# A change to a kernel

A Trainium2 kernel in raw Bass. Each change is traced through the code before it is run; then its result is given, and at the end why.

## The inputs

From the reference program:

~~~python
kernel_name = 'mk_gnn_resnorm_d2_gnn_r8_fd6dff'
_drawn_inputs = setup_inputs
def setup_inputs(seed: int=0):
    np.random.seed(seed)
    _w = jnp.asarray
    def _rec_inputs():
        import jax
        import jax.numpy as jnp
        _gk = jax.random.key(seed)
        x = -0.0009044 + 1 * jax.random.normal(jax.random.fold_in(_gk, 1), (12500, 16), jnp.float32)
        src = jax.random.randint(jax.random.fold_in(_gk, 2), (400000,), 0, 12500, jnp.int32)
        dst = jax.random.randint(jax.random.fold_in(_gk, 3), (400000,), 0, 12500, jnp.int32)
        _o = jnp.argsort(dst, stable=True)
        src = src[_o]
        dst = dst[_o]
        edge_attr_16 = 0.000189758 + 1.00013 * jax.random.normal(jax.random.fold_in(_gk, 11), (400000, 16), jnp.float32)
        edge_attr_2 = jax.random.uniform(jax.random.fold_in(_gk, 12), (400000, 2), jnp.float32, 0.0, 1)
        return (x, src, dst, edge_attr_16, edge_attr_2)
    x, src, dst, edge_attr_16, edge_attr_2 = _rec_inputs()
    def _L0_gnn_setup():
        import jax, jax.numpy as jnp
        import numpy as np
        N_NODES = 12500
        N_EDGES = 400000
        N_CH = 16
        DT_MIN, DT_MAX = (0.01, 2.0)
        EPS = 1e-06
        key = jax.random.key(seed)
        k1, k2, k3 = jax.random.split(key, 3)
        u = jax.random.normal(k1, (N_NODES, N_CH), dtype=jnp.float32)
        edge_index = jax.random.randint(k2, (2, N_EDGES), 0, N_NODES, dtype=jnp.int64)
        edge_attr = jax.random.uniform(k3, (N_EDGES, 2), dtype=jnp.float32)
        dt = jnp.full((1,), 0.2, dtype=jnp.float32)
        g = jnp.full((1,), 9.81, dtype=jnp.float32)
        return {'u': u, 'edge_index': edge_index, 'edge_attr': edge_attr, 'dt': dt, 'g': g}
    _L0_gnn_all = _L0_gnn_setup()
    _L0_gnn_in = {k: v for k, v in _L0_gnn_all.items() if k in ('dt', 'g')}
    del _L0_gnn_all
    def _L1_gnn_setup():
        import jax, jax.numpy as jnp
        import numpy as np
        N_NODES = 12500
        N_EDGES = 400000
        D_FEAT = 16
        key = jax.random.key(seed)
        k1, k2, k3 = jax.random.split(key, 3)
        x = jax.random.normal(k1, (N_NODES, D_FEAT), dtype=jnp.float32)
        edge_index = jax.random.randint(k2, (2, N_EDGES), 0, N_NODES, dtype=jnp.int64)
        edge_attr = jax.random.normal(k3, (N_EDGES, D_FEAT), dtype=jnp.float32)
        return {'x': x, 'edge_index': edge_index, 'edge_attr': edge_attr}
    _L1_gnn_all = _L1_gnn_setup()
    _L1_gnn_in = {k: v for k, v in _L1_gnn_all.items() if k in ()}
    del _L1_gnn_all
    return {'x': x, 'src': src, 'dst': dst, 'edge_attr_16': edge_attr_16, 'edge_attr_2': edge_attr_2, 'L0_gnn_dt': _L0_gnn_in['dt'], 'L0_gnn_g': _L0_gnn_in['g']}
def setup_inputs(seed=0):
    import zlib
    import numpy as np
    out = dict(_drawn_inputs(seed))
    spreads = {}
    factors = {}
    for name, (base, spread) in spreads.items():
        noise = np.random.default_rng([zlib.crc32(name.encode()), seed]).standard_normal(out[name].shape)
        drawn = base * np.exp(spread * noise) if base else spread * noise
        out[name] = jnp.asarray(drawn.astype(out[name].dtype))
    for name, factor in factors.items():
        out[name] = (out[name] * factor).astype(out[name].dtype)
    return out
~~~

## The kernel

This version passes the check below. Parts that the changes do not touch are left out, as marked.

~~~python
import concourse.bass as bass
from concourse import mybir
from contextlib import ExitStack
def gnn_kernel(nc, x, src, dst, edge_attr_16, edge_attr_2, dt_in, g_in, out):
    f32, bf16, f16, i32 = mybir.dt.float32, mybir.dt.bfloat16, mybir.dt.float16, mybir.dt.int32
    ALU = mybir.AluOpType
    ACT = mybir.ActivationFunctionType
    AX = mybir.AxisListType.X
    ds = bass.ds
    P = 128
    NODES, F = x.shape
    EDGES = src.shape[0]
    J = 25
    CH = P * J
    C = EDGES // CH
    assert C * CH == EDGES and C % 2 == 1 and C <= P and C >= 7
    LO = P // F
    HI = -(-NODES // LO)
    HB = -(-HI // 32) * 8
    HCOL = 4 * HB
    LASTB = HI - 3 * HB
    HOT = 3 * HB + -(-LASTB // 4) * 4
    assert 0 < LASTB <= HB and HOT <= HCOL
    WIN = 112
    PWIN = 64
    JA = 13
    PARTS = [(0, JA), (JA, J)]
    JP = 2 * JA
    ENDS = 2 * len(PARTS)
    SPL = 3
    HLV = 2
    V = 2 * F + 2
    ONE = V - 1
    PADN = NODES + 140
    XR = 125
    XC = NODES // XR
    HT = -(-HI // P)
    FULLH = NODES // LO // P
    SIXTEENS = XR // 16 * 16
    RING, LEAD = 13, 12
    assert XR == C
    assert NODES <= 1 << 14 and WIN == 16 * 7 and PWIN == 1 << 6
    FAR = 1 << 15
    EPS = 1e-5
    xparts_d = nc.dram_tensor("xparts_d", [PADN, SPL * F], bf16, kind="Internal").ap()
    rel_d = nc.dram_tensor("rel_d", [C, ENDS * P], f16, kind="Internal").ap()
# ... lines 47 to 51 left out
    with ctx:
        def sb(name, shape, dt):
            return ctx.enter_context(nc.sbuf_tensor(name, shape, dt))
        def pb(name, shape, dt):
            return ctx.enter_context(nc.psum_tensor(name, shape, dt))
        def sem(name):
            return ctx.enter_context(nc.semaphore(name))
# ... lines 59 to 71 left out
        dst_of_node = dst_hots[:, 0:J * PWIN].rearrange("p (j e) -> p j e", j=J)
        dst_far = sb("dst_far", [P, J, PWIN], bf16)
        dst_rel_mem = sb("dst_rel_mem", [P, 2, JP], f32)
        dst_rel = dst_rel_mem[:, :, 0:J]
        at_first = sb("at_first", [P, JP], f32)
        part_rel = sb("part_rel", [P, 2, J], f32)
# ... lines 78 to 81 left out
        lo_hot = sb("lo_hot", [P, J, LO], f16)
        SPREAD = J * HLV * LO * F
        spread_lo = sb("spread_lo", [P, SPREAD + J * LO * F], f16)
        lo_rows = spread_lo[:, SPREAD:].rearrange("p (j l f) -> p j l f", l=LO, f=F)
        dx = sb("dx", [P, J], f32)
        w = sb("w", [P, J], f32)
# ... lines 88 to 90 left out
        PARTW = SPL * V
        parts_mem = sb("parts_mem", [P, J * PARTW + P - PARTW], bf16)
        parts = parts_mem[:, 0:J * PARTW].rearrange("p (j k v) -> p j k v", k=SPL, v=V)
        halves = sb("halves", [P, J, HLV, F], f16)
        spread = spread_lo[:, 0:SPREAD].rearrange("p (j k l f) -> p j k l f", j=J, k=HLV, l=LO)
        fin_mem = sb("fin_mem", [P, HT * LO * V + 5 * HT * LO], f32)
        top = sb("top", [P, J], f32)
        scale = sb("scale", [P, 2, J], f32)
        unscale = sb("unscale", [P, J], f32)
        hi_hot = sb("hi_hot", [P, RING, HCOL], bf16)
        dst_sum = sb("dst_sum", [P, PADN], f32)
        col_h = sb("col_h", [P, HCOL], f16)
        col_i = sb("col_i", [P, P], i32)
        col_f = sb("col_f", [P, P], f32)
        row_i = sb("row_i", [P, 1], i32)
        row_f = sb("row_f", [P, 1], f32)
# ... lines 107 to 110 left out
        before = sb("before", [P, P], f32)
# ... lines 112 to 126 left out
        QS = 8
# ... lines 128 to 132 left out
        PER = 10
        PAY0 = P // 2
        assert PAY0 + JP * (F + 1) <= 512 and ENDS * F <= PAY0
        pay_mem = ps_w[:, PAY0:PAY0 + JP * (F + 1)].rearrange("p (j v) -> p j v", v=F + 1)
        pay = pay_mem[:, 0:J, :]
        x_dst = pay[:, :, 0:F]
        x_dst_parts = pay_mem[:, :, 0:F].rearrange("p (t j) f -> p t j f", t=2)
        x_ends = ps_w[:, 0:ENDS * F].rearrange("p (t e f) -> p t e f", t=2, e=2)
        scaled = ps_x[:, 1, 0:J * F].rearrange("p (j f) -> p j f", f=F)
        left = ps_x[:, 2, 0:J * (F + 1)].rearrange("p (j v) -> p j v", v=F + 1)
        TPB = 512 * 4 // (P * 2)
        turned = ps_x[:, :, :].rearrange("p q n -> p (q n)").bitcast(bf16).rearrange("p (j e) -> p j e", e=P)
# ... lines 145 to 148 left out
        CLEAR = (2 * XC * F, 2 * XC * F + CH)
# ... lines 150 to 184 left out
        neg_rel_ready = sem("neg_rel_ready")
        dst_far_ready = sem("dst_far_ready")
        dst_hot_ready = sem("dst_hot_ready")
        node_hot_ready = sem("node_hot_ready")
        x_dst_ready = sem("x_dst_ready")
# ... lines 190 to 194 left out
        pay_ready = sem("pay_ready")
        lo_ready = sem("lo_ready")
        lo_rows_ready = sem("lo_rows_ready")
        part0_ready = sem("part0_ready")
        left_ready = sem("left_ready")
# ... lines 200 to 234 left out
        PAIRS = (C - 3) // 2
        def bc(ap, axis, n):
            u = ap.unsqueeze(axis)
            shape = list(u.shape)
            shape[axis] = n
            return u.to_broadcast(shape)
        def later(base, g, first):
            return nc.s_assert_within(base + (g - first) * WIN, 0, NODES - 1,
                                      skip_runtime_bounds_check_because="windows are counted up to the one that holds the greatest dst")
        def further_span(eng, c, tab=more_tab):
            return nc.values_load_multi_w_load_instructions(tab[0:1, ds(c, 2)], engines=[eng.engine], min_val=0, max_val=C * (NODES // WIN + 1))[1]
        def further_in(eng, span, body):
            first, last = span
            with eng.If(last > first):
                with eng.Fori(first, last) as g:
                    body(g, first)
        HALF = LO // 2
        turned_src = ps_src[:, :, :].rearrange("p q (h m) -> p (q h) m", m=P)
        def fin_bank(h, half):
            return [ps_x[:, 0, :], ps_x[:, 1, :], ps_x[:, 2, :], ps_w][h % 2 * 2 + half]
        big = fin_mem
        NF = HT * P
        sum_f = big[:, 0:HT * LO * V].rearrange("p (h l v) -> p h l v", h=HT, l=LO)
        rest_v = hi_hot[:, :, :].rearrange("p r c -> p (r c)").bitcast(f32)
        src_t = rest_v[:, 0:HCOL]
        u_all = rest_v[:, HCOL:HCOL + NF].rearrange("p (h m) -> p h m", h=HT)
        tmp_all = rest_v[:, HCOL + NF:HCOL + 2 * NF].rearrange("p (h m) -> p h m", h=HT)
        attr = dst_hots[:, :].bitcast(f32)[:, 0:NF].rearrange("p (h m) -> p h m", h=HT)
        known = nodes_mem[:, :].bitcast(f32)[:, 0:NF].rearrange("p (h m) -> p h m", h=HT)
        stat = big[:, HT * LO * V:HT * LO * V + 5 * HT * LO]
        H2 = HT // 2
        def stats(q, i=None):
            lo, hi = {None: (0, HT), 0: (0, H2), 1: (H2, HT)}[i]
            return stat[:, q * HT * LO + lo * LO:q * HT * LO + hi * LO]
        assert H2 <= 8 and HT - H2 <= 8
        TURN_AT, PART_AT = 3, 7
        TAIL = NODES * F - FULLH * P * P
        TROW, TCOL = TAIL // P, TAIL % P
        SUM_AT, SUMS, ROWS_AT = 13, 8, 6
        FIVES = J // 5
        EARLY = 3
        LATE_AT = {2: 1, 3: 1, 8: 2}
        PIECES = {2: ["x_of_dst"], 3: ["x_in"], 5: ["diff"], 6: ["attr_left"], 7: ["pay", "lo"],
                  9: ["scale"], 10: ["scaled", "attr_parts"], 11: ["left"], 12: ["parts"], 14: ["dst_rel"], 17: ["part_rel"],
                  15: ["spread"], 16: ["spread"], 18: ["spread"], 19: ["spread"], 22: ["spread"], 23: ["spread"], 24: ["slope"]}
        FIRST_PIECES = {0: ["dst_rel", "slope"]}
        SECOND_PIECES = {0: ["attr_left", "rel2", "attr_parts", "dst_rel", "part_rel", "x_of_dst", "x_in", "lo", "diff", "pay", "scale", "scaled", "left", "parts",
                            "slope"] + ["spread"] * 6}
        FIRST_HALF = ["dst_rel", "part_rel", "slope"]
        A_STEPS, B_STEPS, W_STEPS = 2, 16, 3
        NSTEP = A_STEPS + B_STEPS + W_STEPS
        HOTS_FREE, HOTS_READY = 5, 2
        def slot(j):
            return j % RING
        @block.sync
        def _(sp):
            def part_of(rows, c, lo, hi, width):
                return rows[ds(c, 1), lo * P * width:hi * P * width].rearrange("o (p j) -> (o p) j", p=P)
            def load_src(c, b):
                for lo, hi in PARTS:
                    sp.dma_start(src_i[:, b, lo:hi], part_of(src_v, c, lo, hi, 1)).then_inc(src_loaded[b], 16)
            def load_dst(c, b):
                for lo, hi in PARTS:
                    sp.dma_start(dst_i[:, b, lo:hi], part_of(dst_v, c, lo, hi, 1)).then_inc(dst_loaded[b], 16)
            def load_a2(c, b):
                for lo, hi in PARTS:
                    sp.dma_start(a2[:, b, lo * 2:hi * 2], part_of(a2_v, c, lo, hi, 2)).then_inc(a2_loaded[b], 16)
            def load_a16(c, b):
                for lo, hi in PARTS:
                    sp.dma_start(a16[:, b, lo * F:hi * F], part_of(a16_v, c, lo, hi, F)).then_inc(a16_loaded[b], 16)
            def load_rel(c):
                sp.dma_start(rel_all[:, :, :].rearrange("p r e -> p (r e)"), rel_d[ds(c, 1), :].to_broadcast([P, ENDS * P])).then_inc(rel_loaded, 16)
            def load_window(c):
                base = sp.value_load(base_tab[0:1, ds(c, 1)], min_val=0, max_val=NODES - 1)
                sp.dma_start(xwin[0:WIN, :], xparts_d[ds(base, WIN), :]).then_inc(win_loaded, 16)
            load_src(0, 0)
            dst_rows = dst.rearrange("(c e) -> c e", e=CH)
# ... lines 312 to 328 left out
            def reload_src(n, b):
                sp.wait_ge(pay_ready if isinstance(n, int) and n == 0 else lo_ready, n + 1)
                load_src(n + 2, b)
            def reload_edges(m, b):
                sp.wait_ge(dst_rel_ready, m + 1)
                load_dst(m + 2, b)
                sp.wait_ge(x_dst_ready, m + 1)
                load_window(m + 1)
                sp.wait_ge(node_diff_ready, m + 2)
                sp.sem_inc(rel_begun, 1)
                load_rel(m + 2)
                sp.wait_ge(slope_ready, m + 1)
                load_a2(m + 2, b)
                sp.wait_ge(attr_left_ready, m + 1)
                load_a16(m + 2, b)
# ... lines 344 to 376 left out
        def _(pool):
# ... lines 378 to 381 left out
            def gather(k, b, pace=None, first=None):
                pool.wait_ge(src_loaded[b], k * 32 + 32)
                pool.sem_inc(gather_begun, 1)
                for j in range(J):
                    if pace is not None and j % GROUP == 0:
                        pool.wait_ge(hi_hot_free, pace + j)
                        pool.sem_inc(gather_begun, 1)
                    if first is not None and j % GROUP == 0 and first[j // GROUP] is not None:
                        pool.wait_ge(*first[j // GROUP])
                        pool.sem_inc(gather_begun, 1)
# ... lines 392 to 394 left out
            AHEAD, GROUP = 10, 5
# ... lines 396 to 402 left out
            nc.gpsimd.tensor_tensor(attr.rearrange("p h (l f) -> p (h l) f", f=F),
                                    sum_f.rearrange("p h l v -> p (h l) v")[:, :, F + 1:2 * F + 1],
                                    bc(stat[:, 2 * HT * LO:3 * HT * LO], 2, F), ALU.mult).then_inc(attr_ready, 1)
        @block.scalar
        def _(act):
# ... lines 408 to 412 left out
            act.wait_ge(x_loaded, 32)
            nc.scalar.copy(x_split[:, :, 0, :], x_rows.rearrange("p (n f) -> p n f", f=F)).then_inc(xpart0_ready, 1)
            act.wait_ge(xrest_ready, 1)
            nc.scalar.copy(x_split[:, :, 1, :], x_rest).then_inc(xpart1_ready, 1)
            act.wait_ge(zeros_ready, 1)
            act.dma_start(xparts_d[NODES:NODES + P, :], zeros[:, 0:SPL * F]).then_inc(xparts_stored, 16)
            act.dma_start(xparts_d[NODES + P:PADN, :], zeros[0:PADN - NODES - P, 0:SPL * F]).then_inc(xparts_stored, 16)
            act.wait_ge(xparts_ready, 1)
            act.dma_start(xparts_rows[0:SIXTEENS, :], split_rows[0:SIXTEENS, :]).then_inc(xparts_stored, 16)
            act.dma_start(xparts_rows[SIXTEENS:XR, :], split_rows[SIXTEENS:XR, :]).then_inc(xparts_stored, 16)
            nc.scalar.copy(dst_sum[:, 0:CLEAR[0]], zeros[:, 0:1].to_broadcast([P, CLEAR[0]])).then_inc(sums_clear, 1)
            nc.scalar.copy(dst_sum[:, CLEAR[1]:PADN], zeros[:, 0:1].to_broadcast([P, PADN - CLEAR[1]])).then_inc(sums_clear, 1)
            act.wait_ge(rel_ready, 2)
            nc.scalar.copy(dst_sum[:, CLEAR[0]:CLEAR[1]], zeros[:, 0:1].to_broadcast([P, CH])).then_inc(sums_clear, 1)
            def take_turned():
                for q in range(3):
                    nc.scalar.copy(further_node[0:WIN, q * TPB:(q + 1) * TPB, :], turned[0:WIN, q * TPB:(q + 1) * TPB, :])
                return nc.scalar.copy(further_node[0:WIN, J - 1, :], turned_last[0:WIN, :])
            def further_rows(n):
                base = act.value_load(base_tab[0:1, ds(n, 1)], min_val=0, max_val=NODES - 1)
                span = further_span(act, n)
                def more(g, first):
                    act.wait_ge(more_x, g + 1)
                    act.dma_start(xwin_more[0:WIN, :], xparts_d[ds(later(base, g, first), WIN), :]).then_inc(more_loaded, 16)
                    act.wait_ge(more_turned, g + 1)
                    take_turned().then_inc(more_evac, 1)
                further_in(act, span, more)
            def finish(n, k, b, first=False):
                further_rows(n)
                if not first:
                    attr_parts(n, k, b)
                if isinstance(n, int) and n == 0:
                    act.wait_ge(lo_ready, 1)
                    nc.scalar.copy(lo_rows[:, :, :, :], bc(lo_hot[:, :, :], 3, F)).then_inc(lo_rows_ready, 1)
                act.wait_ge(pay_ready, n + 1)
                nc.scalar.copy(parts[:, :, 0, 0:F + 1], pay[:, :, :]).then_inc(part0_ready, 1)
                act.wait_ge(scaled_ready, n + 1)
                if not (isinstance(n, int) and n == 0):
                    act.wait_ge(spread_ready, n * FIVES)
                nc.scalar.copy(halves[:, :, 0, :], scaled[:, :, :]).then_inc(half0_ready, 1)
                act.wait_ge(left_ready, n + 1)
                nc.scalar.copy(parts[:, :, 1, 0:F + 1], left[:, :, :]).then_inc(part1_ready, 1)
                if not (isinstance(n, int) and n == 0):
                    act.wait_ge(lo_ready, n + 1)
                    nc.scalar.copy(lo_rows[:, :, :, :], bc(lo_hot[:, :, :], 3, F)).then_inc(lo_rows_ready, 1)
            def attr_parts(m, k, b, first=False):
                act.wait_ge(a16_loaded[b], k * 32 + 32)
                if not first:
                    act.wait_ge(window_done, m)
                nc.scalar.copy(parts[:, :, 0, F + 1:2 * F + 1], a16[:, b, :].rearrange("p (j f) -> p j f", f=F)).then_inc(attr0_ready, 1)
                act.wait_ge(attr_left_ready, m + 1)
                nc.scalar.copy(parts[:, :, 1, F + 1:2 * F + 1], attr_rest[:, :, :]).then_inc(attr1_ready, 1)
            def node_hot(m, b):
                act.wait_ge(rel_loaded, m * 16 + 16)
                if not (isinstance(m, int) and m == 0):
                    act.wait_ge(x_dst_ready, m)
                nc.scalar.activation(node_of_end[:, :, :], rel_all[:, :, :], ACT.Abs, bias=row_neg[:, 0:1], scale=1.0).then_inc(node_diff_ready, 1)
                act.wait_ge(node_diff_ready, m + 1)
                nc.scalar.activation(node_of_end[:, :, :], node_of_end[:, :, :], ACT.Relu, bias=ones[:, 0:1], scale=-1.0).then_inc(node_hot_ready, 1)
            def dst_hot(m, b):
                act.wait_ge(neg_rel_ready, m + 1)
                if not (isinstance(m, int) and m == 0):
                    act.wait_ge(win_sum_ready, m)
                for j in range(J):
                    far_from = nc.scalar.activation(dst_far[:, j, :], col_h[:, 0:PWIN], ACT.Abs, bias=neg_rel[:, b, j:j + 1], scale=1.0)
                far_from.then_inc(dst_far_ready, 1)
                act.wait_ge(dst_far_ready, m + 1)
                nc.scalar.activation(dst_of_node[:, :, :], dst_far[:, :, :], ACT.Relu, bias=ones[:, 0:1], scale=-1.0).then_inc(dst_hot_ready, 1)
            act.wait_ge(row_neg_ready, 1)
            node_hot(0, 0)
            attr_parts(0, 0, 0, first=True)
            act.wait_ge(tables_ready, 1)
            act.wait_ge(xparts_stored, 64)
            act.wait_ge(rel_stored, 32)
            node_hot(1, 1)
            dst_hot(0, 0)
            finish(0, 0, 0, first=True)
            node_hot(2, 0)
            dst_hot(1, 1)
            with act.Fori(0, PAIRS - 1) as i:
                for b in range(2):
                    finish(i * 2 + (b + 1), i + b, 1 - b)
                    node_hot(i * 2 + (b + 3), 1 - b)
                    dst_hot(i * 2 + (b + 2), b)
            finish(C - 4, PAIRS - 1, 1)
            node_hot(C - 2, 1)
            dst_hot(C - 3, 0)
            finish(C - 3, PAIRS, 0)
            node_hot(C - 1, 0)
            dst_hot(C - 2, 1)
            finish(C - 2, PAIRS, 1)
            dst_hot(C - 1, 0)
            finish(C - 1, PAIRS + 1, 0)
            act.wait_ge(src_done, 1)
            act.wait_ge(hi_hot_free, C * J + LEAD)
            for q in (0, 2):
                nc.scalar.copy(src_t[:, q * HB:(q + 1) * HB], ps_src[:, q, 0:HB]).then_inc(src_in[0], 1)
            def half(t, i):
                return t[:, 0:H2, :] if i == 0 else t[:, H2:HT, :]
            for n in range(2):
                for i in range(2):
                    act.wait_ge(centred, n * 2 + i + 1)
                    nc.scalar.activation(half(tmp_all, i), half(u_all, i), ACT.Square).then_inc(squared, 1)
                for i in range(2):
                    act.wait_ge(var_ready, n * 2 + i + 1)
                    nc.scalar.activation(stats(1, i), stats(0, i), ACT.Sqrt, scale=1.0 / F, bias=lim[:, 3:4]).then_inc(std_ready, 1)
        @block.tensor
        def _(pe):
# ... lines 521 to 532 left out
            def turn(hots):
                for j in range(J):
                    last = nc.tensor.transpose(turned[0:WIN, j, :] if j < 3 * TPB else turned_last[0:WIN, :], hots[:, j, :], ident_b[:, :])
                return last
            def take_row(nodes, window, j):
                return nc.tensor.matmul(ps_x[:, j // PER, (j % PER) * SPL * F:(j % PER + 1) * SPL * F],
                                        nodes[0:WIN, j, :], window, start=True, stop=True)
            def take_rows(nodes, window):
                for j in range(J):
                    last = take_row(nodes, window, j)
                return last
            def part_weights(j):
                return parts_mem[:, j * PARTW:j * PARTW + P]
            def take_sum(j):
                part = int(j >= JA)
                lo, hi = PARTS[part]
                return nc.tensor.matmul(ps_w[:, part * PWIN:(part + 1) * PWIN], part_weights(j), dst_of_node[:, j, :],
                                        start=(j == lo), stop=(j == hi - 1))
            def further_sum():
                for j in range(J):
                    last = nc.tensor.matmul(ps_w[:, 0:WIN], part_weights(j), more_node[:, j, :], start=(j == 0), stop=(j == J - 1))
                return last
            def take_end(r):
                return nc.tensor.matmul(ps_x[:, 0, r * SPL * F:(r + 1) * SPL * F],
                                        node_of_end[0:WIN, r, :], xwin[0:WIN, :], start=True, stop=True)
            def x_of_dst(m):
                pe.wait_ge(win_loaded, m * 16 + 16)
                pe.wait_ge(node_hot_ready, m + 1)
                for r in range(ENDS):
                    last = take_end(r)
                last.then_inc(x_dst_ready, 1)
            def further_rows(n):
                span = further_span(pe, n)
                def more(g, first):
                    pe.wait_ge(more_hot, g + 1)
                    turn(more_node).then_inc(more_turned, 1)
                    pe.wait_ge(more_loaded, g * 16 + 16)
                    pe.wait_ge(more_evac, g + 1)
                    take_rows(further_node, xwin_more[0:WIN, :]).then_inc(more_x, 1)
                further_in(pe, span, more)
            def window_sums_first():
                pe.wait_ge(dst_hot_ready, 1)
                pe.wait_ge(parts_ready, 1)
                for j in range(J):
                    last = take_sum(j)
                last.then_inc(win_sum_ready, 1)
                further_sums(further_span(pe, 0, sum_tab))
            def further_sums(span):
                def more(g, first):
                    pe.wait_ge(more_dhot, g + 1)
                    further_sum().then_inc(more_sum, 1)
                further_in(pe, span, more)
            def first_matmul(out_bank, weights, moving, stop):
                return nc.tensor.matmul(out_bank, weights, moving, start=False, stop=stop)
            def matmul_again(out_bank, weights, moving, stop):
                return nc.tensor.add_instruction(mybir.InstMatmult(
                    name=nc.get_next_instruction_name(), engine=pe.engine, start_tensor_calc=False, stop_tensor_calc=stop,
                    tile_size=(P, P), tile_position=(0, 0), ldweights=False,
                    ins=[pe.lower_ap(moving), pe.lower_ap(weights)], outs=[pe.lower_ap(out_bank)]))
            def tile(c, j, stop, does_sums, does_rows):
                if j % HOTS_READY == 0:
                    pe.wait_ge(hi_hot_ready, c * J + j + min(HOTS_READY, J - j))
                for k in range(HLV):
                    weights = spread[:, j, k, :, :].rearrange("p l f -> p (l f)")
                    for q in range(4):
                        wide = HB if q < 3 else LASTB
                        last = (matmul_again if q else first_matmul)(ps_src[:, q, 0:wide], weights, hi_hot[:, slot(j), q * HB:q * HB + wide],
                                                                     stop and k == HLV - 1)
                    if k == HLV - 1:
                        last.then_inc(hi_hot_free, 1)
                    for s in range((j - SUM_AT) * SUMS + k * SUMS // HLV, (j - SUM_AT) * SUMS + (k + 1) * SUMS // HLV):
                        if does_sums and 0 <= s < J:
                            one = take_sum(s)
                            if s == J - 1:
                                one.then_inc(win_sum_ready, 1)
                    r = (j - ROWS_AT) * 2 + k
                    if does_rows and 0 <= r < ENDS:
                        one = take_end(r)
                        if r == ENDS - 1:
                            one.then_inc(x_dst_ready, 1)
            def turn_sums(h):
                n = min(P, HCOL - h * P)
                if h == 0:
                    pe.wait_ge(win_added, C)
                if h >= 2:
                    pe.wait_ge(fin_free, h - 1)
                for l in range(LO):
                    last = nc.tensor.transpose(fin_bank(h, l // HALF)[0:n, (l % HALF) * SPL * V:(l % HALF + 1) * SPL * V],
                                               dst_sum[0:SPL * V, h * P * LO + l:h * P * LO + l + (n - 1) * LO + 1:LO],
                                               ident[0:SPL * V, 0:SPL * V])
                last.then_inc(fin_dst, 1)
            def stage(c, finish, begin):
# ... lines 625 to 627 left out
                for j in range(J):
                    if j % 5 == 0:
                        pe.wait_ge(spread_ready, c * FIVES + (j // 5 + 1))
                    if j == SUM_AT and finish:
                        pe.wait_ge(dst_hot_ready, c + 2)
                        pe.wait_ge(parts_ready, c + 2)
                        pe.wait_ge(win_added, c + 1)
                    if j == ROWS_AT and begin:
                        pe.wait_ge(win_loaded, c * 16 + 48)
                        pe.wait_ge(node_hot_ready, c + 3)
                        pe.wait_ge(x_dst_added, c + 2)
                    tile(c, j, not finish and j == J - 1, finish, begin)
                    if j == SUM_AT + (J - 1) // SUMS and finish:
                        further_sums(span)
                    if not finish and 0 <= j - TURN_AT < HT:
                        turn_sums(j - TURN_AT)
            pe.wait_ge(tables_ready, 1)
            x_of_dst(0)
            further_rows(0)
            pe.wait_ge(x_dst_added, 1)
            pe.wait_ge(parts_ready, 1)
            x_of_dst(1)
            window_sums_first()
            with pe.Fori(0, C - 2) as i:
# ... lines 652 to 663 left out
        def _(dve):
            v = nc.vector
            count = [0]
            def step(ins):
                count[0] += 1
                ins.then_inc(dve_step, 1)
            def settle(base=0):
                dve.wait_ge(dve_step, base + count[0])
# ... lines 672 to 682 left out
            dve.wait_ge(gi_done, 3)
            step(v.tensor_copy(col_f[:, :], col_i[:, :]))
            step(v.tensor_copy(row_f[:, :], row_i[:, :]))
            v.tensor_scalar(row_neg[:, :], row_i[:, :], -1.0, None, ALU.mult).then_inc(row_neg_ready, 1)
            settle()
            step(v.memset(lim[:, 3:4], EPS))
            step(v.memset(parts[:, :, 0, ONE:ONE + 1], 1.0))
            step(v.tensor_scalar(ident[:, :], col_f[:, :], row_f[:, 0:1], None, ALU.is_equal))
            step(v.tensor_scalar(ident_b[:, :], col_f[:, :], row_f[:, 0:1], None, ALU.is_equal))
            step(v.tensor_scalar(before[:, :], col_f[:, :], row_f[:, 0:1], None, ALU.is_gt))
            settle()
            xr = x_rows.rearrange("p (n f) -> p n f", f=F)
# ... lines 695 to 722 left out
            step(v.tensor_single_scalar(more_i[0:C, 1:2], more_i[0:C, 0:1], 4, ALU.arith_shift_right))
            step(v.tensor_single_scalar(part_i[0:C, 1:2], part_i[0:C, 0:1], PWIN.bit_length() - 1, ALU.arith_shift_right))
            settle()
            step(v.tensor_single_scalar(more_i[0:C, 0:1], more_i[0:C, 1:2], 9363, ALU.mult))
# ... lines 727 to 755 left out
            step(v.tensor_copy(sum_tab[0:1, 0:C + 1], ps_w[0:1, 2 * P:2 * P + C + 1]))
            settle()
            v.tensor_copy(bases_all[:, :, 0:C], ps_x[:, 1, 0:3 * P].rearrange("p (t c) -> p t c", c=P)[:, :, 0:C]).then_inc(tables_ready, 1)
            dve.wait_ge(tables_ready, 1)
            step(v.tensor_copy(by_stage[:, 0, 1:C + 1], sum_tab[0:1, 0:C]))
            step(v.tensor_copy(by_stage[:, 1, 0:C + 1], sum_tab[0:1, 0:C + 1]))
            step(v.tensor_copy(by_stage[:, 2, 0:C + 1], more_tab[0:1, 0:C + 1]))
            step(v.tensor_copy(by_stage[:, 3, 0:C], more_tab[0:1, 1:C + 1]))
            step(v.tensor_copy(by_stage[:, 4, 1:C + 1], base_tab[0:1, 0:C]))
            settle()
            start = count[0]
            def x_dst_add(out_t):
                for q in range(3):
                    n = min(PER, J - q * PER)
                    yield v.tensor_reduce(out_t[:, q * PER:q * PER + n, :],
                                          ps_x[:, q, 0:n * SPL * F].rearrange("p (j k f) -> p j f k", k=SPL, f=F), AX, ALU.add)
            done = {}
            COUNTS = (1 << 14) - 1
            assert C * (NODES // WIN + 1) <= COUNTS
            def load_stage(s):
                sums_first, sums_last, rows_first, rows_last, base, base_a, base_b = nc.values_load_multi_w_load_instructions(
                    stage_tab[0:1, ds(s * QS, QS - 1)], engines=[dve.engine])[1]
                done["window"] = (sums_first & COUNTS, sums_last & COUNTS)
                done["span"] = (rows_first & COUNTS, rows_last & COUNTS)
                done["base"] = base
                done["part_bases"] = (base_a, base_b)
            def finish(n, k, b, piece, base_step):
                def settle_here(mark=None):
                    dve.wait_ge(dve_step, base_step + (count[0] if mark is None else done[mark]))
                if piece == "x_of_dst":
                    if isinstance(n, int) and n == 0:
                        load_stage(n)
                    span = done["span"]
                    dve.wait_ge(x_dst_ready, n + 1)
                    if not (isinstance(n, int) and n == 0):
                        dve.wait_ge(dst_rel_ready, n + 1)
                    if not (isinstance(n, int) and n == 0):
                        dve.wait_ge(win_added, n)
                    step(v.tensor_reduce(x_ends.rearrange("p t e f -> p (t e) f"),
                                         ps_x[:, 0, 0:ENDS * SPL * F].rearrange("p (r k f) -> p r f k", k=SPL, f=F), AX, ALU.add))
                    done["ends"] = count[0]
                    rel_parts = dst_rel_mem[:, b, :].rearrange("p (t j) -> p t j", t=2)
                    step(v.tensor_tensor(at_first[:, :].rearrange("p (t j) -> p t j", t=2), rel_parts,
                                         rel_parts[:, :, 0:1].to_broadcast([P, 2, JA]), ALU.is_equal))
                    settle_here("ends")
                    step(v.tensor_copy(x_dst_parts, bc(x_ends[:, :, 1, :], 2, JA)))
                    settle_here()
                    step(v.tensor_scalar(more_rel[:, :], dst_rel[:, b, :], 0.0, None, ALU.add))
                    step(v.copy_predicated(x_dst_parts, bc(at_first[:, :].rearrange("p (t j) -> p t j", t=2).bitcast(i32), 3, F),
                                           bc(x_ends[:, :, 0, :], 2, JA)))
                    done["x"] = count[0]
                    def more(g, first):
                        settle_here()
                        dve.wait_ge(more_a, g * 5 + 1)
                        v.tensor_tensor(more_node[:, :, :], bc(more_rel[:, :], 2, WIN), bc(col_f[:, 0:WIN], 1, J), ALU.is_equal).then_inc(more_hot, 1)
                        dve.wait_ge(more_hot, g + 1)
                        v.tensor_scalar(more_rel[:, :], more_rel[:, :], float(-WIN), None, ALU.add).then_inc(more_a, 1)
                        dve.wait_ge(more_x, g + 2)
                        for ins in x_dst_add(x_dst_more):
                            ins.then_inc(more_a, 1)
                        dve.wait_ge(more_a, g * 5 + 5)
                        v.tensor_tensor(x_dst[:, :, :], x_dst[:, :, :], x_dst_more[:, :, :], ALU.add).then_inc(more_a, 1)
                    further_in(dve, span, more)
                if piece == "attr_parts":
                    dve.wait_ge(attr_left_ready, n + 1)
                    dve.wait_ge(attr1_ready, n + 1)
                    v.tensor_tensor(parts[:, :, 2, F + 1:2 * F + 1], attr_rest[:, :, :], parts[:, :, 1, F + 1:2 * F + 1], ALU.subtract)
                if piece == "lo":
                    if isinstance(n, int) and n == 0:
                        dve.wait_ge(src_loaded[0], 32)
                    step(v.tensor_single_scalar(lo_i[:, :], src_i[:, b, :], LO - 1, ALU.bitwise_and))
                    step(v.tensor_single_scalar(hi_i[:, :], src_i[:, b, :], LO.bit_length() - 1, ALU.logical_shift_right))
                    settle_here()
                    step(v.tensor_copy(hi_f[:, b, :], hi_i[:, :]))
                    v.tensor_tensor(lo_hot[:, :, :], bc(lo_i[:, :], 2, LO), bc(col_i[:, 0:LO], 1, J), ALU.is_equal).then_inc(lo_ready, 1)
                if piece == "x_in":
                    settle_here("x")
                    dve.wait_ge(more_a, done["span"][1] * 5 + 1)
                    dve.sem_inc(x_dst_added, 1)
                if piece == "diff":
                    dve.wait_ge(slope_ready, n + 1)
                    step(v.tensor_copy(pay[:, :, F], slope[:, :]))
                    dve.wait_ge(gathered[b], (k + 1) * 16 * J)
                    xs = x_src[:, b, :].rearrange("p (j f) -> p j f", f=F)
                    step(v.tensor_tensor(x_dst[:, :, :], x_dst[:, :, :], xs, ALU.subtract))
                if piece == "pay":
                    settle_here()
                    v.tensor_tensor(pay[:, :, 0:F], x_dst, bc(w[:, :], 2, F), ALU.mult).then_inc(pay_ready, 1)
                if piece == "scale":
                    dve.wait_ge(part0_ready, n + 1)
                    step(v.tensor_reduce(top[:, :], pay[:, :, 0:F], AX, ALU.max, apply_absolute_value=True))
                    settle_here()
                    step(v.tensor_single_scalar(top[:, :].bitcast(i32), top[:, :].bitcast(i32), 0x7F800000, ALU.bitwise_and))
                    settle_here()
# ... lines 850 to 852 left out
                    done["unscale"] = count[0]
                    step(v.tensor_scalar(scale[:, b, :].bitcast(i32), top[:, :].bitcast(i32), float(-(14 << 23)), None, ALU.add))
                if piece == "scaled":
                    settle_here("unscale")
                    v.tensor_tensor(scaled, pay[:, :, 0:F], bc(unscale[:, :], 2, F), ALU.mult).then_inc(scaled_ready, 1)
                if piece == "left":
                    dve.wait_ge(part0_ready, n + 1)
                    v.tensor_tensor(left, pay, parts[:, :, 0, 0:F + 1], ALU.subtract).then_inc(left_ready, 1)
                if piece == "parts":
                    dve.wait_ge(scaled_ready, n + 1)
                    dve.wait_ge(half0_ready, n + 1)
                    step(v.tensor_tensor(halves[:, :, 1, :], scaled, halves[:, :, 0, :], ALU.subtract))
                    done["half1"] = count[0]
                    settle_here()
                    dve.wait_ge(left_ready, n + 1)
                    dve.wait_ge(part1_ready, n + 1)
                    v.tensor_tensor(parts[:, :, 2, 0:F + 1], left, parts[:, :, 1, 0:F + 1], ALU.subtract).then_inc(parts_ready, 1)
                if piece == "rel2":
                    dve.wait_ge(dst_rel_ready, n + 1)
                    part_rels(n, b)
                if piece == "spread":
                    at = done.setdefault(piece, 0)
                    done[piece] += 1
                    if at == 0:
                        settle_here("half1")
                        dve.wait_ge(lo_rows_ready, n + 1)
                    spread_half(n, at // 2, at % 2)
                if piece == "attr_left":
                    attr_left(n, b)
            def attr_left(m, b):
                dve.wait_ge(attr0_ready, m + 1)
                v.tensor_tensor(attr_rest[:, :, :], a16[:, b, :].rearrange("p (j f) -> p j f", f=F),
                                parts[:, :, 0, F + 1:2 * F + 1], ALU.subtract).then_inc(attr_left_ready, 1)
            def part_rels(m, b):
                if not (isinstance(m, int) and m < 2):
                    dve.wait_ge(dst_hot_ready, m - 1)
                for part, (lo, hi) in enumerate(PARTS):
                    v.tensor_scalar(part_rel[:, b, lo:hi], dst_rel[:, b, lo:hi], bases_all[:, 1 + part, ds(m, 1)], None, ALU.subtract).then_inc(part_rel_ready, 1)
                dve.wait_ge(part_rel_ready, m * 2 + 2)
                v.tensor_scalar(neg_rel[:, b, :], part_rel[:, b, :], -1.0, None, ALU.mult).then_inc(neg_rel_ready, 1)
            def add_window(n, b, base_step):
                span = done["window"]
                base = nc.s_assert_within(done["base"], 0, NODES - 1,
                                          skip_runtime_bounds_check_because="it is the least dst of a chunk")
                dve.wait_ge(win_sum_ready, n + 1)
                if not (isinstance(n, int) and n == 0):
                    dve.wait_ge(win_added, n)
                win_a, win_b = [dst_sum[0:PARTW, ds(nc.s_assert_within(part_base, 0, NODES - 1,
                                                                       skip_runtime_bounds_check_because="it is the least dst of a part"), PWIN)]
                                for part_base in done["part_bases"]]
                step(v.tensor_tensor(win_a, win_a, ps_w[0:PARTW, 0:PWIN], ALU.add))
                step(v.tensor_scalar(far[:, :], part_rel[:, b, :], float(PWIN), float(FAR), ALU.is_lt, ALU.mult))
                dve.wait_ge(dve_step, base_step + count[0])
                v.tensor_tensor(win_b, win_b, ps_w[0:PARTW, PWIN:2 * PWIN], ALU.add).then_inc(win_added, 1)
                step(v.tensor_tensor(more_rel[:, :], dst_rel[:, b, :], far[:, :], ALU.add))
                def more(g, first):
                    dve.wait_ge(dve_step, base_step + count[0])
                    dve.wait_ge(win_added, n + 1)
                    dve.wait_ge(more_b, g * 2 + 1)
                    v.tensor_tensor(more_node[:, :, :], bc(more_rel[:, :], 2, WIN), bc(col_f[:, 0:WIN], 1, J), ALU.is_equal).then_inc(more_dhot, 1)
                    dve.wait_ge(more_dhot, g + 1)
                    v.tensor_scalar(more_rel[:, :], more_rel[:, :], float(-WIN), None, ALU.add).then_inc(more_b, 1)
                    dve.wait_ge(more_sum, g + 1)
                    wn = dst_sum[0:PARTW, ds(later(base, g, first), WIN)]
                    v.tensor_tensor(wn, wn, ps_w[0:PARTW, 0:WIN], ALU.add).then_inc(more_b, 1)
# ... lines 918 to 920 left out
            def spread_half(n, five, q):
                if q == 0 and isinstance(n, int) and n == 0:
                    dve.wait_ge(xparts_stored, 64)
                elif q == 0:
                    dve.wait_ge(hi_hot_free, n * J + (five * 5 + 5 + LEAD - J))
                tiles = slice(five * 5, five * 5 + 5)
                ins = v.tensor_tensor(spread[:, tiles, q, :, :], lo_rows[:, tiles, :, :], bc(halves[:, tiles, q, :], 2, LO), ALU.mult)
                if q == HLV - 1:
                    ins.then_inc(spread_ready, 1)
            def begin(m, k, b, piece, base_step):
                if piece == "dst_rel":
                    dve.wait_ge(dst_loaded[b], k * 32 + 32)
                    v.tensor_scalar(dst_rel[:, b, :], dst_i[:, b, :], base_all[:, ds(m, 1)], None, ALU.subtract).then_inc(dst_rel_ready, 1)
                if piece == "part_rel":
                    dve.wait_ge(dst_rel_ready, m + 1)
                    part_rels(m, b)
                if piece == "slope":
                    dve.wait_ge(a2_loaded[b], k * 32 + 32)
                    step(v.tensor_scalar(dx[:, :], a2[:, b, 0:2 * J:2], 1e-6, None, ALU.max))
# ... lines 940 to 943 left out
            def one_hot(c, b, j):
                if j % HOTS_FREE == 0:
                    dve.wait_ge(hi_hot_free, c * J + j + min(HOTS_FREE, J - j))
                v.tensor_scalar(hi_hot[:, slot(j), 0:HOT], col_h[:, 0:HOT], hi_f[:, b, j:j + 1], scale[:, b, j:j + 1],
                                ALU.is_equal, ALU.mult).then_inc(hi_hot_ready, 1)
            def late(c, j):
                for _ in range(LATE_AT.get(j, 0)):
                    at = done.setdefault("late", 0)
                    done["late"] += 1
                    spread_half(c, EARLY + at // 2, at % 2)
            def steps_before(c):
                return start + A_STEPS + (A_STEPS + B_STEPS) + c * NSTEP
            def stage(c, b, k_next, k_later, tiles, does_begin, base_step, pieces=PIECES):
# ... lines 957 to 959 left out
                if tiles:
                    load_stage(c + 1)
                    add_window(c, b, base_step)
                    done["window_rel"] = count[0]
                for j in range(J):
                    if tiles:
                        one_hot(c, b, j)
                        late(c, j)
                    for piece in pieces.get(j, []):
                        if piece in FIRST_HALF:
                            if does_begin:
                                begin(c + 2, k_later, b, piece, base_step)
                        else:
                            finish(c + 1, k_next, 1 - b, piece, base_step)
            stage(-2, 0, 0, 0, False, True, start, FIRST_PIECES)
            dve.wait_ge(sums_clear, 3)
            stage(-1, 1, 0, 0, False, True, start + A_STEPS, SECOND_PIECES)
            with dve.Fori(0, PAIRS) as i:
                stage(i * 2, 0, i, i + 1, True, True, steps_before(i * 2))
# ... lines 979 to 984 left out
            def fstep(ins):
                fin[0] += 1
                ins.then_inc(dve_step, 1)
            def fsettle():
                dve.wait_ge(dve_step, fin_base + fin[0])
            def op(ins):
                fstep(ins)
                fsettle()
            def part_sums(h):
                n = min(P, HCOL - h * P)
                dve.wait_ge(fin_dst, h + 1)
                for half in range(2):
                    last_add = v.tensor_reduce(sum_f[0:n, h, half * HALF:(half + 1) * HALF, :],
                                               fin_bank(h, half)[0:n, 0:HALF * SPL * V].rearrange("p (l k v) -> p l v k", k=SPL, v=V),
                                               AX, ALU.add)
                    fstep(last_add) if half == 0 else last_add.then_inc(fin_free, 1)
            dve.wait_ge(dve_step, fin_base)
            done.clear()
            count[0] = 0
            load_stage(C)
            add_window(C - 1, 0, fin_base)
            fin[0] = count[0]
# ... lines 1007 to 1016 left out
            G = HT * LO
            nodes = lambda t: t.rearrange("p h (l f) -> p (h l) f", f=F)
            sums = sum_f.rearrange("p h l v -> p (h l) v")
            def blocks(t, i):
                return nodes(t if i is None else t[:, 0:H2, :] if i == 0 else t[:, H2:HT, :])
# ... lines 1022 to 1044 left out
            for n in range(2):
# ... lines 1046 to 1049 left out
                for i in range(2):
                    op(v.tensor_reduce(stats(3, i), blocks(u_all, i), AX, ALU.add))
                    op(v.tensor_scalar(stats(3, i), stats(3, i), 1.0 / F, None, ALU.mult))
                    v.tensor_tensor(blocks(u_all, i), blocks(u_all, i), bc(stats(3, i), 2, F), ALU.subtract).then_inc(centred, 1)
                for i in range(2):
                    dve.wait_ge(squared, n * 2 + i + 1)
# ... lines 1056 to 1061 left out
_INS = ['x', 'src', 'dst', 'edge_attr_16', 'edge_attr_2', 'L0_gnn_dt', 'L0_gnn_g']
def kernel(**inputs):
# ... lines 1064 to 1069 left out
    for name in _INS:
        a = _np.ascontiguousarray(inputs[name])
        arrays[f"in_{name}_dram"] = a
        args.append(nc.dram_tensor(f"in_{name}_dram", a.shape, _mybir.dt.from_np(a.dtype), kind="ExternalInput").ap())
    out = nc.dram_tensor("out_0_dram", inputs['x'].shape, _mybir.dt.float32, kind="ExternalOutput").ap()
# ... lines 1075 to 1078 left out
~~~

## The check

Each version is built for the chip and then run in the instruction-level simulator with its race detector on. The run must end, and the outputs must be finite and agree with the reference within bounds. A version can fail by a data race, a semaphore race, a deadlock, NaN or inf, wrong values, a read of memory that it has not written, or a refusal by the build. The simulator fills memory that was never written with NaN and refuses most reads of bytes that still belong to an earlier tile.

## Change 1, to the kernel above

~~~diff
--- before.py
+++ after.py
@@ -278,7 +278,7 @@
                   9: ["scale"], 10: ["scaled", "attr_parts"], 11: ["left"], 12: ["parts"], 14: ["dst_rel"], 17: ["part_rel"],
                   15: ["spread"], 16: ["spread"], 18: ["spread"], 19: ["spread"], 22: ["spread"], 23: ["spread"], 24: ["slope"]}
         FIRST_PIECES = {0: ["dst_rel", "slope"]}
-        SECOND_PIECES = {0: ["attr_left", "rel2", "attr_parts", "dst_rel", "part_rel", "x_of_dst", "x_in", "lo", "diff", "pay", "scale", "scaled", "left", "parts",
+        SECOND_PIECES = {0: ["attr_left", "rel2", "first_hot", "lo", "load", "attr_parts", "dst_rel", "part_rel", "x_of_dst", "x_in", "diff", "pay", "scale", "scaled", "left", "parts",
                             "slope"] + ["spread"] * 6}
         FIRST_HALF = ["dst_rel", "part_rel", "slope"]
         A_STEPS, B_STEPS, W_STEPS = 2, 16, 3
@@ -441,9 +441,6 @@
                 further_rows(n)
                 if not first:
                     attr_parts(n, k, b)
-                if isinstance(n, int) and n == 0:
-                    act.wait_ge(lo_ready, 1)
-                    nc.scalar.copy(lo_rows[:, :, :, :], bc(lo_hot[:, :, :], 3, F)).then_inc(lo_rows_ready, 1)
                 act.wait_ge(pay_ready, n + 1)
                 nc.scalar.copy(parts[:, :, 0, 0:F + 1], pay[:, :, :]).then_inc(part0_ready, 1)
                 act.wait_ge(scaled_ready, n + 1)
@@ -481,11 +478,12 @@
             act.wait_ge(row_neg_ready, 1)
             node_hot(0, 0)
             attr_parts(0, 0, 0, first=True)
+            act.wait_ge(lo_ready, 1)
+            nc.scalar.copy(lo_rows[:, :, :, :], bc(lo_hot[:, :, :], 3, F)).then_inc(lo_rows_ready, 1)
             act.wait_ge(tables_ready, 1)
             act.wait_ge(xparts_stored, 64)
             act.wait_ge(rel_stored, 32)
             node_hot(1, 1)
-            dst_hot(0, 0)
             finish(0, 0, 0, first=True)
             node_hot(2, 0)
             dst_hot(1, 1)
@@ -783,8 +781,6 @@
                 def settle_here(mark=None):
                     dve.wait_ge(dve_step, base_step + (count[0] if mark is None else done[mark]))
                 if piece == "x_of_dst":
-                    if isinstance(n, int) and n == 0:
-                        load_stage(n)
                     span = done["span"]
                     dve.wait_ge(x_dst_ready, n + 1)
                     if not (isinstance(n, int) and n == 0):
@@ -816,6 +812,10 @@
                         dve.wait_ge(more_a, g * 5 + 5)
                         v.tensor_tensor(x_dst[:, :, :], x_dst[:, :, :], x_dst_more[:, :, :], ALU.add).then_inc(more_a, 1)
                     further_in(dve, span, more)
+                if piece == "load":
+                    load_stage(n)
+                if piece == "first_hot":
+                    v.tensor_tensor(dst_of_node[:, :, :], bc(col_f[:, 0:PWIN], 1, J), bc(part_rel[:, b, :], 2, PWIN), ALU.is_equal).then_inc(dst_hot_ready, 1)
                 if piece == "attr_parts":
                     dve.wait_ge(attr_left_ready, n + 1)
                     dve.wait_ge(attr1_ready, n + 1)
~~~

### Trace

1. The hunks in diff order:
 - `SECOND_PIECES`: `lo` moves from after `x_in` to after `rel2`. New pieces `first_hot` and `load` appear on either side of it. Touches `lo_i`, `hi_i`, `hi_f`, `lo_hot`, `dst_of_node`, `stage_tab`.
 - Scalar `finish`: the n == 0 block (`wait_ge(lo_ready, 1)` and the `lo_rows` copy with `lo_rows_ready`) is removed.
 - Scalar prologue: that wait and copy now follow `attr_parts(0, 0, 0, first=True)`, and `dst_hot(0, 0)` is removed.
 - Vector `x_of_dst`: `load_stage(0)` is removed.
 - Vector `finish`: `load` calls `load_stage(n)`. `first_hot` writes `dst_of_node` from `col_f` and `part_rel`, incrementing `dst_hot_ready`.

2. Which indices does `first_hot` get? `stage(-1, 1, ...)` calls `finish(c + 1, k_next, 1 - b, ...)`, so n = 0 and b = 0. `rel2` just before it runs `part_rels(0, 0)`, which writes `part_rel[:, 0, 0:13]` and `[13:25]` and then executes `dve.wait_ge(part_rel_ready, 2)`. Every later Vector instruction is behind that wait, so the new read sees finished bytes. `col_f` was stepped and settled in setup.

3. Is the operand legal and the value the same? Both inputs are f32 in SBUF broadcast to [128, 25, 64], and the output is bf16 [128, 25, 64]. There is no PSUM operand, and all start at partition 0. The old form was Relu(1 - |col - rel|), which for whole numbers is 1 at equality and 0 elsewhere. `is_equal` gives the same ones and zeros, including for part_rel of 64 or more, which matches no column.

4. Can the early write of `dst_of_node` hit a live tenant of `dst_hots`? The old Scalar write came after `tables_ready`, `xparts_stored` 64 and `rel_stored` 32. The new one comes after `tables_ready` (a Vector wait in setup) and `sums_clear` 3, but not after `xparts_stored` 64. Setup users of `dst_hots`, if any, are in left-out lines, so nothing is concluded. The first PE reader waits for `dst_hot_ready` 1, which `first_hot` supplies.

5. Does moving `lo` starve anything? It waits `src_loaded[0]` at 32, met by `load_src(0, 0)`'s two DMAs. It steps `lo_i` and `hi_i`, calls `settle_here()`, then writes `hi_f[:, 0, :]` and `lo_hot`. The reload of `src_i` half 0 waits `pay_ready` 1, and `pay` is later on the Vector queue than the settled reads. The step count of the stage stays the same, since neither new piece calls `step`.

6. Could Scalar and Vector block each other at the moved `lo_ready` wait? Scalar has by then issued `sums_clear` three times, `node_hot(0, 0)`, and `attr_parts`. Vector runs `attr_left` (needs `attr0_ready` 1, given inside `attr_parts`), then `rel2` (needs `dst_rel_ready` 1 from stage -2), `first_hot`, `lo`. None of these needs anything behind Scalar's wait. The cycle does not exist.

7. Is the `lo_rows` copy now too early for its bytes? It used to follow the `xparts_stored` 64 wait. It writes `spread_lo` from element 6400 to 9600. `spread_half` at n = 0 waits `xparts_stored` 64 before writing elements below 6400, suggesting that the node parts lie there: 100 * 3 * 16 = 4800 elements, which would fit under 6400 if they start at the front. The declaration of `x_split` is left out, so this stays an open possibility only.

8. Does `load` leave `done["span"]` in time? It stands before `x_of_dst` in the list, and `load_stage` fills `window`, `span`, `base` and `part_bases`. `by_stage` was settled before. Between `load` and `x_of_dst` come `attr_parts`, `dst_rel` and `part_rel`, which do not overwrite those keys. The reading side is satisfied.

9. What did the removed `dst_hot(0, 0)` do besides the one-hot? Its waits were `neg_rel_ready` 1 only (m = 0 skips `win_sum_ready`). Its increments were `far_from.then_inc(dst_far_ready, 1)` and `dst_hot_ready` by 1. `first_hot` replaces the second. Does anything replace the first? No added line names `dst_far_ready`.

10. Counts for the next call, `dst_hot(1, 1)`. It passes `neg_rel_ready` 2 (`part_rels(0, 0)` and `part_rels(1, 1)` on Vector) and `win_sum_ready` 1 (from `window_sums_first`). It issues 25 `ACT.Abs` activations; the last raises `dst_far_ready` from 0 to 1. Then comes `act.wait_ge(dst_far_ready, m + 1)`, that is at least 2. The only printed increment is the one in `dst_hot`, and any further one would come from a later call behind this same wait on the same queue. Scalar cannot pass.

11. Is Scalar sure to arrive there? `finish(0, 0, 0, first=True)` needs `pay_ready`, `scaled_ready` and `left_ready`, produced by Vector; `node_hot(2, 0)` needs `rel_loaded` 48 and `x_dst_ready` 2. The third rel load waits `x_dst_ready` 1 and `node_diff_ready` 2, both met, and PE reaches `x_of_dst(1)` after `parts_ready` 1. So the queue gets to `dst_hot(1, 1)`.

12. What do the others do? `dst_hot_ready` stands at 1. PE at `SUM_AT` in stage 0 executes `pe.wait_ge(dst_hot_ready, 2)` and stops. Vector then lacks `hi_hot_free` increments and the next `win_sum_ready`. In the passing code the balance was exact: call m brought `dst_far_ready` to m + 1. With one call gone every later wait is one short, a middle trip or the last (m = 124 wants 125 and could see at most 124) included.

13. Weighing. The missing `dst_far_ready` increment is certain on every schedule and stops Scalar in the prologue. The earlier writes to `dst_of_node` and `lo_rows` are possible overlaps resting on unseen declarations, and rank below it. The forecast is a hang at `act.wait_ge(dst_far_ready, 2)`, with PE waiting for `dst_hot_ready` 2.

Verdict before the run: it deadlocks (chance of passing: 3 in 100).

### Result

The version deadlocked.

~~~text
DeadlockException: Deadlock detected!
simulate(): machine quiescent with 36 timeline(s) still parked — deadlock:
  core 0 I-148: parked on SemWait { wait: SyncWait { sync_type: semaphore, id: 141, ant_name: Some("attr_left_ready"), wait_mode: sem_ge_imm, wait_value: Some(2), wait_reg: None }, receive_overhead_ns: 0 }
  core 0 I-2037: parked on SemWait { wait: SyncWait { sync_type: semaphore, id: 156, ant_name: Some("hi_hot_ready"), wait_mode: sem_ge_reg, wait_value: None, wait_reg: Some("PE_tmp_2034") }, receive_overhead_ns: 29 }
~~~

## Trying a fix

Step 10 found it: Scalar never passes `dst_hot(1, 1)`. `attr_parts(1)`, behind it, never raises `attr0_ready` to 2, so Vector stops at tile 6: Sync's `attr_left_ready` 2 fails, and PE's `hi_hot_ready` stays 7, short of 8. Only two parked waits are printed.

~~~diff
--- before.py
+++ after.py
@@ -474,5 +474,5 @@
                     far_from = nc.scalar.activation(dst_far[:, j, :], col_h[:, 0:PWIN], ACT.Abs, bias=neg_rel[:, b, j:j + 1], scale=1.0)
                 far_from.then_inc(dst_far_ready, 1)
-                act.wait_ge(dst_far_ready, m + 1)
+                act.wait_ge(dst_far_ready, m)
                 nc.scalar.activation(dst_of_node[:, :, :], dst_far[:, :, :], ACT.Relu, bias=ones[:, 0:1], scale=-1.0).then_inc(dst_hot_ready, 1)
             act.wait_ge(row_neg_ready, 1)
~~~

Calls of `dst_hot` now start at m = 1, so call m leaves `dst_far_ready` at m, and the wait again counts exactly its own call's activations, through m = 124. `dst_hot_ready` keeps its old count, because `first_hot` supplies the first increment. The remaining risk is an overlap of the earlier `dst_of_node` or `lo_rows` write with left-out setup tenants, or an unseen waiter on `dst_far_ready`; both seem less likely than a pass. Chance of passing: 82 in 100.

The patched version passed the check.

The passing run bears out the forecast: the hang is gone, and no race showed at the earlier `dst_of_node` and `lo_rows` writes; it was not run on a chip. The patch cures the fault and gives up no part of the change, since the wait still holds Relu until its own call's last Abs. "Sync's `attr_left_ready` 2" rests on `reload_edges`, whose call sites are left out, so that reading is likely, not shown.

## Why change 1 failed

The rule comes from the code: a wait passes only once its semaphore has reached the count that it names. Before the change, `dst_hot(0, 0)` gave the one increment that made a threshold of `m + 1` right for every later call. The patched threshold `m` counts from the first call that remains. A chip would hang on the failing version as well, since no instruction supplies the missing increment (not run).

The trace in hindsight. The forecast was right; steps 9 and 10 decided it. Step 12 is false: "PE at `SUM_AT` in stage 0 executes `pe.wait_ge(dst_hot_ready, 2)` and stops". PE parks earlier, at j = 6, on `hi_hot_ready`. Also false there: "Vector then lacks `hi_hot_free` increments and the next `win_sum_ready`"; Vector parks first on `attr0_ready` 2. Step 13 repeats the first error with "PE waiting for `dst_hot_ready` 2". The tile number and Vector's wait are counted from the printed code: the message gives a register for PE's count and prints no wait of Vector or Scalar. Step 9 is false in "Its waits were `neg_rel_ready` 1 only": the call also waited for its own `dst_far_ready` 1, though nothing turns on it. Steps 4 and 7 left overlaps open on left-out declarations. The patched version keeps those early writes and the simulator raised no race, so they are no fault under this check.

To carry over. When a call is removed or replaced by another instruction, list every semaphore that the call incremented, internal ones included, and recount each wait on them that counted on those increments.
